# A change to a kernel

A Trainium2 kernel in Tile for eight cores. Each change is traced through the code before it is run; then its result is given, and at the end why.

## The inputs

From the reference program:

~~~python
kernel_name = 'mk_conv_seq_d1_conv_nchw512_be1c3b'
_drawn_inputs = setup_float32
def setup_float32(seed: int = 0):
    np.random.seed(seed)
    _w = jnp.asarray
    def _rec_inputs():
        import jax
        import jax.numpy as jnp
        _gk = jax.random.key(0)
        x = 7.22e-05 + 1 * jax.random.normal(jax.random.fold_in(_gk, 1), (16, 512, 32, 32), jnp.float32)
        return x
    x = _rec_inputs()
    def _L0_conv_setup():
        import jax, jax.numpy as jnp
        import numpy as np
        EPS_W = 0.0001
        EPS_PIX = 1e-08
        B_CONTRIB = 0.3
        def normalize_weight(w, eps=EPS_W):
            O = w.shape[0]
            fan_in = w.size // O
            wf = w.reshape(O, fan_in)
            n = jnp.linalg.norm(wf, axis=1, keepdims=True)
            alpha = np.float32(np.sqrt(1.0 / fan_in, dtype=np.float32))
            return (wf / (eps + alpha * n)).reshape(w.shape)
        def pixnorm(x, eps=EPS_PIX):
            return x / jnp.sqrt(jnp.mean(x * x, axis=-1, keepdims=True) + eps)
        key = jax.random.key(0)
        k1, k2, k3 = jax.random.split(key, 3)
        B, C, H, W = (16, 512, 32, 32)
        x = jax.random.normal(k1, (B, C, H, W), dtype=jnp.float32)
        w_proj = jax.random.normal(k2, (3 * C, C, 1, 1), dtype=jnp.float32)
        w_out = jax.random.normal(k3, (C, C, 1, 1), dtype=jnp.float32)
        return {'x': x, 'w_proj': w_proj, 'w_out': w_out}
    _L0_conv_all = _L0_conv_setup()
    _L0_conv_in = {k: v for k, v in _L0_conv_all.items() if k in ('w_proj', 'w_out', )}
    del _L0_conv_all
    return {
        "x": x,
        "L0_conv_w_proj": _L0_conv_in["w_proj"],
        "L0_conv_w_out": _L0_conv_in["w_out"],
    }
def setup_float32(seed=0):
    import zlib
    import numpy as np
    out = dict(_drawn_inputs(seed))
    spreads = {}
    factors = {}
    for name, (base, spread) in spreads.items():
        noise = np.random.default_rng([zlib.crc32(name.encode()), seed]).standard_normal(out[name].shape)
        drawn = base * np.exp(spread * noise) if base else spread * noise
        out[name] = jnp.asarray(drawn.astype(out[name].dtype))
    for name, factor in factors.items():
        out[name] = (out[name] * factor).astype(out[name].dtype)
    return out
def setup_inputs():
    return {k: jnp.asarray(v).astype(jnp.bfloat16) for k, v in setup_float32(0).items()}
~~~

## The kernel

This version passes the check below.

~~~python
import heapq
import math
from collections import deque
from concourse import mybir, bass
from concourse.libnrt import PhysicalAddress, get_dma_mask_from_physical, logical_to_physical_core_id
from concourse.masks import make_identity
BF = mybir.dt.bfloat16
F32 = mybir.dt.float32
ACT = mybir.ActivationFunctionType
ALU = mybir.AluOpType
ET = mybir.EngineType
AX = mybir.AxisListType
NB, CT, NP, NQ, N = 2, 4, 4, 4, 1024
WIN, NST, NMM = 2, 2, 4
HOR, SLACK, BAL, YU = 9.0, 1600.0, 5000.0, 2.2
ORDER = [(0, p, q) for p in range(2) for q in range(NQ)]
ORDER += [(0, p, q) for p in range(2, NP) for q in range(2)]
ORDER += [(0, 2, 2), (0, 2, 3), (1, 0, 0), (0, 3, 2), (1, 1, 0), (0, 3, 3), (1, 0, 1), (1, 2, 0), (1, 3, 0)]
ORDER += [(1, p, 1) for p in range(1, NP)] + [(1, p, q) for q in range(2, NQ) for p in range(NP)]
EPS_W, EPS_PIX, B_C = 1e-4, 1e-8, 0.3
A_C = 1.0 - B_C
DIV = math.sqrt(A_C * A_C + B_C * B_C)
def input_shard_spec():
    return {"x": (("core_a", "core_b", "hbm"), None, None, None)}
def kernel(tc, ins, outs):
    nc = tc.nc
    x, wp, wo, out = ins["x"], ins["L0_conv_w_proj"], ins["L0_conv_w_out"], outs[0]
    PE, V, S, G = nc.tensor, nc.vector, nc.scalar, nc.gpsimd
    xv = x[:, :, :, :].rearrange("b (t p) h w -> b p t (h w)", p=128)
    ov = out[:, :, :, :].rearrange("b (t p) h w -> b t p (h w)", p=128)
    ovr = out[:, :, :, :].rearrange("(r b) c h w -> b r c (h w)", b=NB)
    wpv = wp[:, :, :, :].rearrange("(p e t d) c u v -> e d p t (c u v)", p=NP, e=2, t=3, d=64)
    wov = wo[:, :, :, :].rearrange("(t p) c u v -> p t (c u v)", p=128)
    events = [(0, 0, 4, 0, 512), (0, 0, 4, 512, 512), (1, 0, 4, 0, 256), (1, 0, 4, 256, 256), (1, 0, 4, 512, 256),
              (1, 0, 2, 768, 256), (1, 2, 2, 768, 256)]
    from contextlib import ExitStack
    with ExitStack() as es:
        pool = lambda name, bufs, **k: es.enter_context(tc.tile_pool(name=name, bufs=bufs, **k))
        cp = pool("const", 1)
        dp = pool("dram", 1, space=bass.MemoryType.DRAM)
        wk = pool("work", 3)
        qkp = pool("qk", 6)
        ppool = pool("probs", 5)
        ps_s = pool("ps_s", NST, space=bass.MemoryType.PSUM)
        ps_m = pool("ps_m", NMM, space=bass.MemoryType.PSUM)
        land = [dp.tile([7, nt, 128, nf], BF, name=f"land{i}") for i, (b, t0, nt, f0, nf) in enumerate(events)]
        ys = [cp.tile([128, nt, nf], BF, name=f"y{i}") for i, (b, t0, nt, f0, nf) in enumerate(events)]
        cc = es.enter_context(tc.collective(
            replica_groups=[list(range(8))], shared_outs=[l[:] for l in land], sems=len(events)))
        es.enter_context(tc.manual_schedule(engines={ET.PE, ET.Pool, ET.DVE, ET.Activation}))
        wr = cp.tile([128, NP, 3, 512], BF, name="wr")
        wor = cp.tile([128, CT, 512], BF, name="wor")
        xs = [cp.tile([128, CT, N], BF, name=f"x{b}") for b in range(NB)]
        for e, q in ((0, nc.sync), (1, nc.scalar)):
            q.dma_start(out=wr[e * 64:e * 64 + 64, 0], in_=wpv[e][:, 0])
        for f, q in ((0, nc.sync), (512, nc.scalar)):
            q.dma_start(out=xs[0][:, :, f:f + 512], in_=xv[0][:, :, f:f + 512])
        for p in range(1, NP):
            for e in range(2):
                nc.sync.dma_start(out=wr[e * 64:e * 64 + 64, p], in_=wpv[e][:, p])
        nc.sync.dma_start(out=wor[:], in_=wov)
        nc.sync.dma_start(out=xs[1][:], in_=xv[1])
        ident = cp.tile([128, 128], BF, name="ident")
        make_identity(nc, ident[:])
        epsc = cp.tile([128, 1], F32, name="epsc")
        G.memset(epsc[:], EPS_PIX)
        S.preload_act_table_set("natural_log_exp_and_others")
        warm = cp.tile([128, 512], BF, name="warm")
        V.memset(warm[:], 0.0)
        pw = ps_s.tile([128, 2, 2, 256], F32, name="st")
        for i in range(10):
            PE.matmul(pw[:, i % 2].rearrange("p a b -> p (a b)"), warm[:, 0:128], warm[:], start=True, stop=True)
        ev, seq = [], [0]
        free, ready = dict(ACT=0.0, DVE=0.0, POOL=0.0), dict(ACT=[], DVE=[], POOL=[])
        done, mm, nm = {}, [0.0] * NMM, [0]
        def push(t, chain):
            if chain:
                seq[0] += 1
                heapq.heappush(ev, (t, seq[0], chain))
        def drain_events(t):
            while True:
                best = (ev[0][0], "") if ev else (1e30, "")
                for eng, q in ready.items():
                    while q and q[0][3][0] is None:
                        heapq.heappop(q)
                    if q:
                        best = min(best, (max(free[eng], q[0][4]), eng)) if len(q) == 1 else \
                            min(best, (max(free[eng], min(z[4] for z in q)), eng))
                if best[0] > t:
                    return
                if best[1] == "":
                    t0, _, chain = heapq.heappop(ev)
                    opts, mark = chain[0][:2]
                    if isinstance(opts, (int, float)):
                        push(t0 + opts, chain[1:])
                        continue
                    prio = chain[0][2] if len(chain[0]) > 2 else 1
                    box = [chain]
                    for o in opts:
                        seq[0] += 1
                        heapq.heappush(ready[o[0]], (prio, seq[0], o, box, t0))
                    continue
                now, eng = best
                prio, _, (_, dur, emit), box, t0 = heapq.heappop(ready[eng])
                chain, box[0] = box[0], None
                e = free[eng] = max(now, t0) + dur
                emit()
                if chain[0][1] is not None:
                    chain[0][1](e)
                push(e + 60, chain[1:])
        def dn(*name):
            return lambda e: done.__setitem__(name, e + 100)
        def fr(*name):
            k = nm[0] % NMM
            nm[0] += 1
            mm[k] = 1e17
            def mark(e):
                mm[k] = e + 60
                if name:
                    done[name] = e + 100
            return mark
        wnorm = cp.tile([128, 16], F32, name="wnorm")
        wscale = cp.tile([128, 16], F32, name="wscale")
        wT = [cp.tile([128, CT, 384], BF, name=f"wT{p}") for p in range(NP)]
        woT = [cp.tile([128, CT, 128], BF, name=f"woT{c}") for c in range(CT)]
        def w_prep(srcs, col, mul, names, t0):
            n, left, ws_ = len(srcs), [len(srcs)], wscale[:, col:col + len(srcs)]
            def square(i, act):
                sq = wk.tile([128, 512], BF, name="wsq")
                acc = wnorm[:, col + i:col + i + 1]
                if act:
                    S.activation(sq[:], srcs[i], ACT.Square, accum_out=acc)
                else:
                    V.scalar_tensor_tensor(out=sq[:], in0=srcs[i], scalar=1.0, in1=srcs[i], op0=ALU.mult, op1=ALU.mult,
                                           accum_out=acc)
            def root():
                S.activation(ws_, wnorm[:, col:col + n], ACT.Ln)
                S.activation(ws_, ws_, ACT.Exp, scale=0.5)
            def inv():
                V.tensor_scalar(ws_, ws_, EPS_W * math.sqrt(512.0), 1.0 / mul, op0=ALU.add, op1=ALU.mult)
                V.reciprocal(ws_, ws_)
            def scale(i):
                scaled[names[i]] = wk.tile([128, 512], BF, name="ws", bufs=6)
                V.tensor_scalar(scaled[names[i]][:], srcs[i], wscale[:, col + i:col + i + 1], None, op0=ALU.mult)
            def last(e):
                left[0] -= 1
                if not left[0]:
                    push(e + 60, [([("ACT", 200, root)], None), ([("DVE", 200, inv)], None)] +
                         [([("DVE", 260, lambda i=i: scale(i))], dn("s", *names[i])) for i in range(n)])
            for i in range(n):
                push(t0, [([("ACT", 620, lambda i=i: square(i, True)), ("DVE", 600, lambda i=i: square(i, False))], last)])
        scaled = {}
        def w_transpose(name, dst):
            pt = ps_m.tile([128, CT, 128], BF, name="pt", tag="mm")
            for c in range(CT):
                PE.transpose(pt[:, c, :], scaled[name][:, c * 128:c * 128 + 128], ident[:])
            return [([("DVE", 331, lambda: V.tensor_copy(dst, pt[:])), ("ACT", 500, lambda: S.copy(dst, pt[:]))], fr(*name), 0)]
        qkv = {}
        def qkv_proj(b, p, t):
            if t == 0:
                d = dict(
                    raw=wk.tile([128, 8, 384], BF, name="raw"), ve=qkp.tile([128, 8, 2, 65], BF, name="ve"),
                    qkT=qkp.tile([128, 2, N], BF, name="qkT"), ms=wk.tile([128, 8, 6], F32, name="ms"),
                    r=wk.tile([128, 8, 6], BF, name="r"), qkn=wk.tile([128, 8, 256], BF, name="qkn"))
                qkv[b, p] = d
                G.memset(d["ve"][:, :, :, 64:65], 1.0)
            d = qkv[b, p]
            raw, ms, r = d["raw"], d["ms"], d["r"]
            pm = ps_m.tile([128, 384], F32, name="pm", tag="mm")
            for c in range(CT):
                PE.matmul(pm[:], xs[b][:, c, t * 128:t * 128 + 128], wT[p][:, c, :], start=c == 0, stop=c == CT - 1)
            chain = [([("DVE", 465, lambda: V.tensor_copy(raw[:, t, :], pm[:])),
                       ("ACT", 500, lambda: S.copy(raw[:, t, :], pm[:]))], fr(), 0)]
            if t % 2:
                two = raw[:, t - 1:t + 1, :]
                sq = [None]
                def square(act):
                    sq[0] = wk.tile([128, 2, 384], BF, name="sq")
                    if act:
                        S.activation(sq[0][:], two, ACT.Square)
                    else:
                        G.tensor_tensor(sq[0][:], two, two, op=ALU.mult)
                chain.append(([("ACT", 750, lambda: square(True)), ("POOL", 1600, lambda: square(False))], None))
                chain.append(([("DVE", 865, lambda: V.tensor_reduce(
                    ms[:, t - 1:t + 1, :], sq[0][:].rearrange("p t (s d) -> p t s d", d=64), axis=AX.X, op=ALU.add))],
                    dn("R", b, p, t)))
            if t % 4 == 3:
                hs = slice(t - 3, t + 1)
                rw = raw[:, hs, :].rearrange("p t (s d) -> p t s d", d=64)
                def root():
                    ln = wk.tile([128, 4, 6], F32, name="ln")
                    S.activation(ln[:], ms[:, hs, :], ACT.Ln, bias=epsc[:, 0:1], scale=1.0 / 64)
                    S.activation(r[:, hs, :], ln[:], ACT.Exp, scale=-0.5)
                def qk_(eng):
                    eng.tensor_tensor(d["qkn"][:, hs, :].rearrange("p t (s d) -> p t s d", d=64), rw[:, :, 0:4, :],
                                      r[:, hs, 0:4].unsqueeze(3).to_broadcast([128, 4, 4, 64]), op=ALU.mult)
                def v_():
                    G.tensor_tensor(d["ve"][:, hs, :, 0:64], rw[:, :, 4:6, :],
                                    r[:, hs, 4:6].unsqueeze(3).to_broadcast([128, 4, 2, 64]), op=ALU.mult)
                chain.append(([("ACT", 400, root)], None))
                chain.append(([("POOL", 1900, lambda: qk_(G)), ("DVE", 1140, lambda: qk_(V))], dn("A", b, p, t)))
                chain.append(([("POOL", 1000, v_)], dn("V", b, p, t // 4)))
            return chain
        def qkv_transpose(b, p, h):
            d = qkv[b, p]
            pt = ps_m.tile([128, 2, 512], BF, name="pt", tag="mm")
            for s_ in range(2):
                for i in range(4):
                    PE.transpose(pt[:, s_, i * 128:i * 128 + 128], d["qkn"][:, h * 4 + i, s_ * 128:s_ * 128 + 128], ident[:])
            return [([("DVE", 600, lambda: V.tensor_copy(d["qkT"][:, :, h * 512:h * 512 + 512], pt[:])),
                  ("ACT", 960, lambda: S.copy(d["qkT"][:, :, h * 512:h * 512 + 512], pt[:]))], fr("T", b, p, h), 0)]
        probs = {}
        def scores(u, jj):
            b, p, q = u
            if jj == 0:
                probs[u] = ppool.tile([128, 4, 2, 2, 256], BF, name="P")
            qkT = qkv[b, p]["qkT"]
            st = ps_s.tile([128, 2, 2, 256], F32, name="st")
            for k in range(2):
                j = 2 * jj + k
                for e in range(2):
                    sl = slice(e * 64, e * 64 + 64)
                    PE.matmul(st[:, e, k, :], qkT[sl, 1, j * 128:j * 128 + 128], qkT[sl, 0, q * 256:q * 256 + 256],
                              start=True, stop=True)
            return st
        def exps(u, jj, st):
            S.activation(probs[u][:, jj], st[:], ACT.Exp, scale=0.125)
        oall = {}
        oT = [cp.tile([128, NQ, NP, 256], BF, name=f"oT{b}") for b in range(NB)]
        po_ = {}
        def av(u, j0=0, j1=8):
            b, p, q = u
            P, ve = probs[u], qkv[b, p]["ve"]
            if j0 == 0:
                po_[u] = ps_m.tile([128, 2, 2, 65], F32, name="po", tag="mm"), fr("AV", u)
            po, mark = po_[u]
            for e in range(2):
                for i in range(2):
                    for j in range(j0, j1):
                        PE.matmul(po[:, i, e, :], P[:, j // 2, e, j % 2, i * 128:i * 128 + 128], ve[:, j, e, :],
                                  start=(j == 0 if j1 - j0 == 8 else j == e == i == 0),
                                  stop=(j == 7 if j1 - j0 == 8 else j == 7 and e == i == 1))
            if j1 < 8:
                return []
            def norm():
                oall[u] = wk.tile([128, 2, 2, 64], BF, name="oall", bufs=5)
                rl = wk.tile([128, 2, 2], F32, name="rl")
                V.reciprocal(rl[:], po[:, :, :, 64])
                V.tensor_tensor(oall[u][:], po[:, :, :, 0:64], rl[:].unsqueeze(3).to_broadcast([128, 2, 2, 64]), op=ALU.mult)
            return [([("DVE", 450, norm)], mark, 0)]
        def o_transpose(us):
            pt = ps_m.tile([128, len(us), 256], BF, name="pt", tag="mm")
            for k, u in enumerate(us):
                for i in range(2):
                    PE.transpose(pt[:, k, i * 128:i * 128 + 128], oall[u][:, i].rearrange("p e d -> p (e d)"), ident[:])
            b, p, q = us[0]
            if len(us) == 1:
                dst, src = oT[b][:, q, p, :], pt[:, 0, :]
            elif us[1][2] == q:
                dst, src = oT[b][:, q, p:p + 2, :], pt[:]
            else:
                dst, src = oT[b][:, q:q + 2, p, :], pt[:]
            m = fr()
            def mark(e):
                m(e)
                for u in us:
                    done["OT", u] = e + 100
            return [([("DVE", 70 + 131 * len(us), lambda: V.tensor_copy(dst, src)),
                      ("ACT", 130 + 215 * len(us), lambda: S.copy(dst, src))], mark, 0)]
        pm_ = {}
        def out_proj(b, q, ch, p0=0, p1=NP):
            if p0 == 0:
                pm_[b, q, ch] = ps_m.tile([128, 2, 256], F32, name="pm", tag="mm"), fr("Y", b, q, ch)
            pm, mark = pm_[b, q, ch]
            for c in range(2):
                for p in range(p0, p1):
                    PE.matmul(pm[:, c, :], woT[2 * ch + c][:, p, :], oT[b][:, q, p, :], start=p == 0 and (p1 - p0 == NP or c == 0),
                              stop=p == NP - 1 and (p1 - p0 == NP or c == 1))
            if p1 < NP:
                return []
            for n, (eb, t0, nt, f0, nf) in enumerate(events):
                if eb == b and t0 <= 2 * ch < t0 + nt and f0 <= q * 256 < f0 + nf:
                    break
            dst = ys[n][:, 2 * ch - t0:2 * ch - t0 + 2, q * 256 - f0:q * 256 - f0 + 256]
            def res():
                V.scalar_tensor_tensor(out=dst, in0=xs[b][:, 2 * ch:2 * ch + 2, q * 256:q * 256 + 256], scalar=A_C / DIV,
                                       in1=pm[:], op0=ALU.mult, op1=ALU.add)
            chain = [([("DVE", 598, res)], mark, 0)]
            if 2 * ch + 2 == t0 + nt and q * 256 + 256 == f0 + nf:
                m0 = mark
                chain[0] = (chain[0][0], lambda e: (m0(e), print("EVENT", n, e, flush=True)), 0)
                if n < len(events) - 2:
                    chain.append(([("POOL", 500, lambda: send(n))], None))
                    chain.append((10000 if n < 2 else 6000, None))
                    chain.append(([("POOL", 500, lambda: receive(n))], None))
                elif n == len(events) - 1:
                    chain.append(([("POOL", 500, last_pieces)], None))
            return chain
        first = [True]
        def store_own(n, q):
            b, t0, nt, f0, nf = events[n]
            q.dma_start(out=ov[b, t0:t0 + nt, :, f0:f0 + nf].rearrange("t p f -> p t f"), in_=ys[n][:])
        def store_others(n, q, arm):
            b, t0, nt, f0, nf = events[n]
            ld, sem = land[n], cc.sems[n]
            tot = 0
            for rr in range(1, 8):
                ph = logical_to_physical_core_id(arm.logical + rr, 0)
                tot += get_dma_mask_from_physical(ph, arm.pa.phys).bit_count()
            cc.wait_inc(sem, tot, acquire=[ld[:]])
            q.dma_start(out=ovr[b, 1:8, t0 * 128:(t0 + nt) * 128, f0:f0 + nf], in_=ld.rearrange("r t p f -> r (t p) f"))
        def remote(n, arm):
            r = arm.logical % 8
            pa = PhysicalAddress.from_phys(logical_to_physical_core_id(arm.logical - r, 0))
            mask = get_dma_mask_from_physical(arm.pa.phys, pa.phys)
            cc.remote_dma(land[n][r - 1].rearrange("t p f -> p t f"), ys[n][:], remote_sem=cc.sems[n],
                          pid=pa.pnc, routing_id=pa.rid, dma_engine_mask=mask)
        def send(n):
            for arm in tc.SwitchCoreId([ET.Pool, ET.SP], n=128):
                if arm.logical % 8 == 0:
                    if first[0]:
                        cc.wait_entry_barrier(synchronizes=[land[n][:]])
                    store_own(n, nc.sync)
                else:
                    remote(n, arm)
            first[0] = False
        def receive(n):
            for arm in tc.SwitchCoreId([ET.Pool, ET.SP], n=128):
                if arm.logical % 8 == 0:
                    store_others(n, nc.sync, arm)
        def last_pieces():
            n = len(events) - 2
            for arm in tc.SwitchCoreId([ET.Pool, ET.SP, ET.Activation], n=128):
                if arm.logical % 8 == 0:
                    store_own(n, nc.sync)
                    store_own(n + 1, nc.scalar)
                    store_others(n, nc.sync, arm)
                    store_others(n + 1, nc.scalar, arm)
                else:
                    remote(n, arm)
                    remote(n + 1, arm)
        units = ORDER
        pos = {u: n for n, u in enumerate(units)}
        first_use = {}
        for n, (b, p, q) in enumerate(units):
            first_use.setdefault((b, p), n)
        work = []
        def add(urg, cost, needs, name, emit):
            work.append((urg, len(work), cost, needs, name, emit))
        for (b, p), n in first_use.items():
            if b == 0:
                for t in range(3):
                    add(n - 8.0, 264, [("s", "w", p, t)], ("w", p, t),
                        lambda p=p, t=t: w_transpose(("w", p, t), wT[p][:, :, t * 128:t * 128 + 128]))
            for t in range(8):
                add(n - 6 + 0.4 * t - 9 * (n == 0), 790, [("w", p, t) for t in range(3)], ("A", b, p, t),
                    lambda b=b, p=p, t=t: qkv_proj(b, p, t))
            for h in range(2):
                add(n - 2.5 - 9 * (n == 0), 528, [("A", b, p, 4 * h + 3)], ("T", b, p, h), lambda b=b, p=p, h=h: qkv_transpose(b, p, h))
        for c in range(CT):
            add(13, 264, [("s", "wo", c)], ("wo", c), lambda c=c: w_transpose(("wo", c), woT[c][:]))
        end = units[-1]
        for n, u in enumerate(units):
            b, p, q = u
            need = [("V", b, p, 0), ("V", b, p, 1)]
            if u == end:
                add(n + 1.5, 792, [("P3", u)] + need, ("AVA", u), lambda u=u: av(u, 0, 6))
                add(n + 1.6, 264, [("P", u)], ("AVB", u), lambda u=u: av(u, 6, 8))
            else:
                add(n + 1.6, 1056, [("P", u)] + need, ("AV", u), lambda u=u: av(u))
        pairs = [[(0, p, q), (0, p, q + 1)] for p in range(NP) for q in (0, 2)]
        pairs += [[(1, p, q), (1, p + 1, q)] for q in range(NQ) for p in (0, 2)]
        pairs[-1:] = [[u] for u in pairs[-1]]
        for us in pairs:
            add(max(pos[u] for u in us) + 2.6, 132 * len(us), [("AV", u) for u in us], ("OT", us), lambda us=us: o_transpose(us))
        for b in range(NB):
            for q in range(NQ):
                last = max(pos[b, p, q] for p in range(NP))
                for ch in range(2):
                    w = [("wo", c) for c in range(2 * ch, 2 * ch + 2)]
                    f = lambda *a, b=b, q=q, ch=ch: out_proj(b, q, ch, *a)
                    if (b, q) == (1, NQ - 1):
                        add(last + 1.55, 788, [("OT", (b, p, q)) for p in range(NP - 1)] + w, ("YA", b, q, ch), lambda f=f: f(0, NP - 1))
                        add(last + 3.2, 263, [("OT", (b, NP - 1, q))], ("YB", b, q, ch), lambda f=f: f(NP - 1, NP))
                    else:
                        add(last + YU, 1050, [("OT", (b, p, q)) for p in range(NP)] + w, ("Y", b, q, ch), f)
        work.sort(key=lambda w: w[:2])
        st_free, ns, backlog, act_end = [0.0] * NST, 0, [0], [0.0]
        tiles = deque((u, jj) for u in units for jj in range(4))
        for p, t0 in enumerate((3500.0, 7000.0, 22000.0, 40000.0)):
            w_prep([wr[:, p, t_, :] for t_ in range(3)], 3 * p, 1.0, [("w", p, t_) for t_ in range(3)], t0)
        w_prep([wor[:, c, :] for c in range(CT)], 12, B_C / DIV, [("wo", c) for c in range(CT)], 55000.0)
        t = 5000.0
        while work or tiles:
            drain_events(t)
            cur = pos[tiles[0][0]] if tiles else 99
            def start(need):
                return max([done.get(z, 1e18) for z in need], default=0.0)
            def pick(t, cur):
                for i, w in enumerate(work):
                    if w[0] > cur + HOR:
                        break
                    if start(w[3]) <= t and (w[4][0] in ("AVB", "YB") or mm[nm[0] % NMM] <= t):
                        return i
                return None
            if tiles:
                n, tl = 0, list(tiles)[:WIN]
                for i, (u, jj) in enumerate(tl):
                    b, p, q = u
                    need = [("T", b, p, 0), ("T", b, p, 1)]
                    if jj == 0 and pos[u] >= 5:
                        need.append(("AV", units[pos[u] - 5]))
                    if start(need) <= t and st_free[(ns + i) % NST] <= t + 108:
                        n += 1
                    else:
                        break
                hungry = max(act_end[0] - t, 0) + 904 * backlog[0] < SLACK
                rem = sum(w[2] for w in work) + (263 + 108) * len(tiles)
                want = min(len(tl), WIN if rem > 904 * len(tiles) + BAL else 1)
                if n >= want and (hungry or pick(t, cur) is None):
                    t += 108
                    for i in range(n):
                        u, jj = tiles.popleft()
                        print("MODEL", 4, t, "S", u, jj, flush=True)
                        st = scores(u, jj)
                        t += 263
                        backlog[0] += 1
                        def mark(e, u=u, jj=jj, k=ns % NST):
                            st_free[k] = e + 100
                            backlog[0] -= 1
                            act_end[0] = e
                            if jj >= 2:
                                done["P3" if jj == 2 else "P", u] = e + 150
                        st_free[ns % NST] = 1e17
                        ns += 1
                        push(t + 150, [([("ACT", 904, lambda u=u, jj=jj, st=st: exps(u, jj, st))], mark, 0)])
                    t += 108
                    continue
            best = pick(t, cur)
            if best is None:
                t += 25
                if t > 1e6:
                    raise RuntimeError(f"no work can start: {[w[4] for w in work[:8]]} {tiles}")
                continue
            urg, _, cost, needs, name, emit = work.pop(best)
            print("MODEL", dict(w=4, wo=4, A=4, T=8, AV=32, AVA=24, AVB=8, OT=2 * (len(name[1]) if name[0] == "OT" else 0), Y=8, YA=6, YB=2)[name[0]], t, name, flush=True)
            t += cost
            push(t + 60, emit())
        drain_events(1e9)
~~~

## The check

Each version is built for the chip and then run in the instruction-level simulator with its race detector on. The run must end, and the outputs must be finite and agree with the reference within bounds. A version can fail by a data race, a semaphore race, a deadlock, NaN or inf, wrong values, a read of memory that it has not written, or a refusal by the build. The simulator fills memory that was never written with NaN and refuses most reads of bytes that still belong to an earlier tile. Tile gives a tile its slot at its first write; tiles of one tag take their slots in the order in which the code first writes them, while other ready work may be reordered; a deadlock over slots is found when the kernel is built.

## Change 1, to the kernel above

~~~diff
--- before.py
+++ after.py
@@ -18,6 +18,7 @@
 ORDER += [(0, 2, 2), (0, 2, 3), (1, 0, 0), (0, 3, 2), (1, 1, 0), (0, 3, 3), (1, 0, 1), (1, 2, 0), (1, 3, 0)]
 ORDER += [(1, p, 1) for p in range(1, NP)] + [(1, p, q) for q in range(2, NQ) for p in range(NP)]
 EPS_W, EPS_PIX, B_C = 1e-4, 1e-8, 0.3
+SAFE = 160.0
 A_C = 1.0 - B_C
 DIV = math.sqrt(A_C * A_C + B_C * B_C)
 def input_shard_spec():
@@ -39,8 +40,8 @@
         cp = pool("const", 1)
         dp = pool("dram", 1, space=bass.MemoryType.DRAM)
         wk = pool("work", 3)
-        qkp = pool("qk", 6)
-        ppool = pool("probs", 5)
+        qkp = pool("qk", 8)
+        ppool = pool("probs", 4)
         ps_s = pool("ps_s", NST, space=bass.MemoryType.PSUM)
         ps_m = pool("ps_m", NMM, space=bass.MemoryType.PSUM)
         land = [dp.tile([7, nt, 128, nf], BF, name=f"land{i}") for i, (b, t0, nt, f0, nf) in enumerate(events)]
@@ -126,7 +127,7 @@
         def w_prep(srcs, col, mul, names, t0):
             n, left, ws_ = len(srcs), [len(srcs)], wscale[:, col:col + len(srcs)]
             def square(i, act):
-                sq = wk.tile([128, 512], BF, name="wsq")
+                sq = wk.tile([128, 512], BF, name="wsq", bufs=1)
                 acc = wnorm[:, col + i:col + i + 1]
                 if act:
                     S.activation(sq[:], srcs[i], ACT.Square, accum_out=acc)
@@ -140,7 +141,7 @@
                 V.tensor_scalar(ws_, ws_, EPS_W * math.sqrt(512.0), 1.0 / mul, op0=ALU.add, op1=ALU.mult)
                 V.reciprocal(ws_, ws_)
             def scale(i):
-                scaled[names[i]] = wk.tile([128, 512], BF, name="ws", bufs=6)
+                scaled[names[i]] = wk.tile([128, 512], BF, name="ws", bufs=4)
                 V.tensor_scalar(scaled[names[i]][:], srcs[i], wscale[:, col + i:col + i + 1], None, op0=ALU.mult)
             def last(e):
                 left[0] -= 1
@@ -155,13 +156,67 @@
             for c in range(CT):
                 PE.transpose(pt[:, c, :], scaled[name][:, c * 128:c * 128 + 128], ident[:])
             return [([("DVE", 331, lambda: V.tensor_copy(dst, pt[:])), ("ACT", 500, lambda: S.copy(dst, pt[:]))], fr(*name), 0)]
+        safe = [cp.tile([128, 32], BF, name=f"safe{b}") for b in range(NB)]
+        for b in range(NB):
+            G.memset(safe[b][:], 1.0)
+        ones = cp.tile([128, 1], BF, name="ones")
+        G.memset(ones[:], 1.0)
+        bad = [cp.tile([1, 1], mybir.dt.int32, name=f"bad{b}") for b in range(NB)]
+        bad_reg = {}
+        def flag(b):
+            pf = ps_m.tile([1, 32], F32, name="pf", tag="mm")
+            PE.matmul(pf[:], ones[:], safe[b][:], start=True, stop=True)
+            def low():
+                lo = wk.tile([1, 1], F32, name="lo")
+                V.tensor_reduce(lo[:], pf[:], axis=AX.X, op=ALU.min)
+                V.tensor_scalar(bad[b][:], lo[:], 127.5, None, op0=ALU.is_lt)
+            return [([("DVE", 200, low)], fr("F", b), 0)]
+        def load_flag(b):
+            bad_reg[b] = nc.values_load(bad[b][0:1, 0:1], engines=[ET.PE, ET.Activation, ET.DVE])
+            done["FL", b] = 0.0
+            return []
+        def guard(us, name):
+            done[name] = 0.0
+            with tc.If(bad_reg[us[0][0]] > 0):
+                for u in us:
+                    attention_with_max(u)
+            return []
+        def attention_with_max(u):
+            b, p, q = u
+            qkT, ve = qkv[b, p]["qkT"], qkv[b, p]["ve"]
+            for i0 in (q * 256, q * 256 + 128):
+                of = wk.tile([128, 128], BF, name="of", bufs=1)
+                for e in range(2):
+                    sl = slice(e * 64, e * 64 + 64)
+                    st = ps_s.tile([128, 2, 512], F32, name="st")
+                    for k in range(2):
+                        PE.matmul(st[:, k, :], qkT[sl, 0, i0:i0 + 128], qkT[sl, 1, k * 512:k * 512 + 512], start=True, stop=True)
+                    mx = wk.tile([128, 4], F32, name="mx", bufs=1)
+                    V.tensor_reduce(mx[:, 0:1], st[:].rearrange("p a b -> p (a b)"), axis=AX.X, op=ALU.max)
+                    V.tensor_scalar(mx[:, 1:2], mx[:, 0:1], -0.125, None, op0=ALU.mult)
+                    pr = wk.tile([128, 1024], BF, name="pr", bufs=1)
+                    S.activation(pr[:], st[:].rearrange("p a b -> p (a b)"), ACT.Exp, bias=mx[:, 1:2], scale=0.125,
+                                 accum_out=mx[:, 2:3])
+                    pt = ps_m.tile([128, 8, 128], BF, name="pt", tag="mm")
+                    for j in range(8):
+                        PE.transpose(pt[:, j, :], pr[:, j * 128:j * 128 + 128], ident[:])
+                    prT = wk.tile([128, 8, 128], BF, name="prT", bufs=1)
+                    V.tensor_copy(prT[:], pt[:])
+                    po = ps_m.tile([128, 64], F32, name="po", tag="mm")
+                    for j in range(8):
+                        PE.matmul(po[:], prT[:, j, :], ve[:, j, e, 0:64], start=j == 0, stop=j == 7)
+                    V.reciprocal(mx[:, 3:4], mx[:, 2:3])
+                    V.tensor_scalar(of[:, e * 64:e * 64 + 64], po[:], mx[:, 3:4], None, op0=ALU.mult)
+                pt = ps_m.tile([128, 128], BF, name="pt", tag="mm")
+                PE.transpose(pt[:], of[:], ident[:])
+                V.tensor_copy(oT[b][:, q, p, i0 - q * 256:i0 - q * 256 + 128], pt[:])
         qkv = {}
         def qkv_proj(b, p, t):
             if t == 0:
                 d = dict(
                     raw=wk.tile([128, 8, 384], BF, name="raw"), ve=qkp.tile([128, 8, 2, 65], BF, name="ve"),
                     qkT=qkp.tile([128, 2, N], BF, name="qkT"), ms=wk.tile([128, 8, 6], F32, name="ms"),
-                    r=wk.tile([128, 8, 6], BF, name="r"), qkn=wk.tile([128, 8, 256], BF, name="qkn"))
+                    r=wk.tile([128, 8, 6], BF, name="r"), qkn=wk.tile([128, 8, 256], BF, name="qkn", bufs=2))
                 qkv[b, p] = d
                 G.memset(d["ve"][:, :, :, 64:65], 1.0)
             d = qkv[b, p]
@@ -191,13 +246,20 @@
                     ln = wk.tile([128, 4, 6], F32, name="ln")
                     S.activation(ln[:], ms[:, hs, :], ACT.Ln, bias=epsc[:, 0:1], scale=1.0 / 64)
                     S.activation(r[:, hs, :], ln[:], ACT.Exp, scale=-0.5)
+                def check():
+                    c1 = wk.tile([128, 8, 4], F32, name="c1")
+                    c2 = wk.tile([128, 8, 4], BF, name="c2")
+                    G.tensor_tensor(c1[:], ms[:, :, 0:4], r[:, :, 0:4], op=ALU.mult)
+                    G.tensor_tensor(c1[:], c1[:], r[:, :, 0:4], op=ALU.mult)
+                    G.tensor_scalar(c2[:], c1[:], SAFE, None, op0=ALU.is_le)
+                    G.tensor_tensor(safe[b][:], safe[b][:], c2[:].rearrange("p t s -> p (t s)"), op=ALU.mult)
                 def qk_(eng):
                     eng.tensor_tensor(d["qkn"][:, hs, :].rearrange("p t (s d) -> p t s d", d=64), rw[:, :, 0:4, :],
                                       r[:, hs, 0:4].unsqueeze(3).to_broadcast([128, 4, 4, 64]), op=ALU.mult)
                 def v_():
                     G.tensor_tensor(d["ve"][:, hs, :, 0:64], rw[:, :, 4:6, :],
                                     r[:, hs, 4:6].unsqueeze(3).to_broadcast([128, 4, 2, 64]), op=ALU.mult)
-                chain.append(([("ACT", 400, root)], None))
+                chain.append(([("ACT", 400, root)], None if t < 7 else lambda e: push(e + 60, [([("POOL", 500, check)], dn("C", b, p))])))
                 chain.append(([("POOL", 1900, lambda: qk_(G)), ("DVE", 1140, lambda: qk_(V))], dn("A", b, p, t)))
                 chain.append(([("POOL", 1000, v_)], dn("V", b, p, t // 4)))
             return chain
@@ -373,6 +435,20 @@
         pairs[-1:] = [[u] for u in pairs[-1]]
         for us in pairs:
             add(max(pos[u] for u in us) + 2.6, 132 * len(us), [("AV", u) for u in us], ("OT", us), lambda us=us: o_transpose(us))
+        groups = [[(0, p, q) for p in range(NP) for q in (h, h + 1)] for h in (0, 2)]
+        groups += [[(1, p, q) for p in range(NP)] for q in range(NQ)]
+        groups[-1:] = [groups[-1][:-1], groups[-1][-1:]]
+        for b in range(NB):
+            first_y = min(max(pos[u] for u in g) for g in groups if g[0][0] == b)
+            add(first_y - 1, 60, [("C", b, p) for p in range(NP)], ("F", b), lambda b=b: flag(b))
+            add(first_y - 0.5, 100, [("F", b)], ("FL", b), lambda b=b: load_flag(b))
+        gate = {}
+        for n, g in enumerate(groups):
+            last = max(pos[u] for u in g)
+            for u in g:
+                gate[u] = ("G", n)
+            add(last + (1.5 if n == len(groups) - 2 else YU - 0.1), 100, [("OT", u) for u in g] + [("FL", g[0][0])], ("G", n),
+                lambda g=g, n=n: guard(g, ("G", n)))
         for b in range(NB):
             for q in range(NQ):
                 last = max(pos[b, p, q] for p in range(NP))
@@ -380,10 +456,10 @@
                     w = [("wo", c) for c in range(2 * ch, 2 * ch + 2)]
                     f = lambda *a, b=b, q=q, ch=ch: out_proj(b, q, ch, *a)
                     if (b, q) == (1, NQ - 1):
-                        add(last + 1.55, 788, [("OT", (b, p, q)) for p in range(NP - 1)] + w, ("YA", b, q, ch), lambda f=f: f(0, NP - 1))
-                        add(last + 3.2, 263, [("OT", (b, NP - 1, q))], ("YB", b, q, ch), lambda f=f: f(NP - 1, NP))
+                        add(last + 1.55, 788, [gate[b, 0, q]] + w, ("YA", b, q, ch), lambda f=f: f(0, NP - 1))
+                        add(last + 3.2, 263, [gate[b, NP - 1, q]], ("YB", b, q, ch), lambda f=f: f(NP - 1, NP))
                     else:
-                        add(last + YU, 1050, [("OT", (b, p, q)) for p in range(NP)] + w, ("Y", b, q, ch), f)
+                        add(last + YU, 1050, [gate[b, 0, q]] + w, ("Y", b, q, ch), f)
         work.sort(key=lambda w: w[:2])
         st_free, ns, backlog, act_end = [0.0] * NST, 0, [0], [0.0]
         tiles = deque((u, jj) for u in units for jj in range(4))
@@ -400,7 +476,7 @@
                 for i, w in enumerate(work):
                     if w[0] > cur + HOR:
                         break
-                    if start(w[3]) <= t and (w[4][0] in ("AVB", "YB") or mm[nm[0] % NMM] <= t):
+                    if start(w[3]) <= t and (w[4][0] in ("AVB", "YB", "FL", "G") or mm[nm[0] % NMM] <= t):
                         return i
                 return None
             if tiles:
@@ -408,8 +484,8 @@
                 for i, (u, jj) in enumerate(tl):
                     b, p, q = u
                     need = [("T", b, p, 0), ("T", b, p, 1)]
-                    if jj == 0 and pos[u] >= 5:
-                        need.append(("AV", units[pos[u] - 5]))
+                    if jj == 0 and pos[u] >= 4:
+                        need.append(("AV", units[pos[u] - 4]))
                     if start(need) <= t and st_free[(ns + i) % NST] <= t + 108:
                         n += 1
                     else:
@@ -443,7 +519,7 @@
                     raise RuntimeError(f"no work can start: {[w[4] for w in work[:8]]} {tiles}")
                 continue
             urg, _, cost, needs, name, emit = work.pop(best)
-            print("MODEL", dict(w=4, wo=4, A=4, T=8, AV=32, AVA=24, AVB=8, OT=2 * (len(name[1]) if name[0] == "OT" else 0), Y=8, YA=6, YB=2)[name[0]], t, name, flush=True)
+            print("MODEL", dict(w=4, wo=4, A=4, T=8, AV=32, AVA=24, AVB=8, F=1, FL=0, G=0, OT=2 * (len(name[1]) if name[0] == "OT" else 0), Y=8, YA=6, YB=2)[name[0]], t, name, flush=True)
             t += cost
             push(t + 60, emit())
         drain_events(1e9)
~~~

### Trace

1. Hunks in order.
- `SAFE = 160.0` is added.
- `qkp` goes from 6 to 8 slots and `ppool` from 5 to 4.
- `wsq` goes to 1 buffer, `ws` from 6 to 4, `qkn` from 3 to 2.
- New tiles are `safe`, `ones` and `bad`. New functions are `flag` (one `mm` bank, PE then DVE), `load_flag`, `guard` (a `tc.If`) and `attention_with_max` (tags `st` and `mm`, and six work tiles).
- `check` runs on Pool after `root` at t = 7.
- Work items F, FL and G are added, and Y, YA and YB now need `gate`.
- `pick` exempts FL and G from the `mm` slot test.
- The scores' AV distance becomes 4.

2. Space, since the pools look nearly full. Bytes per partition before: const 83332, work 48304, qk 6 × 6176 = 37056, probs 5 × 8192 = 40960, together 209652. The resizes add 12352 and remove 8192 + 2048 + 2048 + 4096, giving 205620. New tiles: safe 128, ones 2, bad 8, lo 12, c1 384, c2 192, of 256, mx 16, pr 2048, prT 2048, about 5094. The total is near 210714, plus roughly 260 of padding. The Trainium skill's SBUF page leaves about 208 KiB = 212992 after the descriptor scratch, so about 2 KB remains.

3. PSUM: `st` at `[128, 2, 512]` F32 is 4096 bytes, the same two banks as before. `pt` at `[128, 8, 128]` BF is 2048 bytes. Two times two plus four is eight banks.

4. Flag arithmetic. `safe` starts at 1.0 from a Pool memset. `check` multiplies in `c2`, read from `ms[:, :, 0:4]` and `r[:, :, 0:4]`, 32 values that the items up to t = 7 have written by then. `ms*r*r` is about 64, below 160. The matmul `ones[128,1]` by `safe[128,32]` gives 128 in each column, and 128 < 127.5 is false, so `bad` is 0. All Pool operands lie in SBUF, and the PSUM reader is VectorE. The branch is not meant to be taken with this data.

5. Names: does `load_flag` come after the write of `bad`? FL needs `("F", b)`, which `fr("F", b)` sets only after `low` has been emitted. G needs FL, so `bad_reg` exists. All four F needs come from `dn("C", b, p)`. Order of names holds.

6. `ws` with 4 slots: scale 4 (p = 1, second) needs the transpose of scale 0. Set p = 0 starts at 3500 and p = 1 at 7000; the `("w", 0, t)` items have urgency -8 and go early. Later sets start at 22000, 40000 and 55000, long after their predecessors' transposes can start. `wsq` has one writer per tile and no later reader, so a single slot merely serialises.

7. `qkn` with 2 slots: block k needs the transposes of block k-2. The tight case is (1,3), n = 20, with A urgency from 14.0, against (1,1), n = 16, with T urgency 13.5. T sorts first. `probs` with 4 slots matches `units[pos[u] - 4]`. With eight `qk` slots there are eight (b, p) blocks, so the fallback still finds `qkT` and `ve` alive.

8. The If block and its slots. `manual_schedule` covers PE, Pool, DVE and Activation, so program order on those engines is the emission order of this Python. An If block is a discrete unit: nothing outside it can be interleaved with its contents. Inside, each `u` makes four `st` tiles and ten `mm` tiles, going round the 2-slot and 4-slot rings repeatedly. Question: when `guard` emits, has every earlier tile of those tags had its reader emitted?

9. Readers are deferred. Scores write `st` at once, but `exps` is pushed: `push(t + 150, [([("ACT", 904, ...` and runs only when `drain_events` reaches it. `backlog` counts exactly the `st` tiles whose `exps` is not yet emitted. `guard` never calls `drain_events` and tests neither `backlog` nor `st_free`.

10. When is G picked? While tiles remain, scores go first if `n >= want and (hungry or ...)`. Group 0 ends at (0,3,1), position 11, so its G has urgency 13.1; group 1 ends at (0,3,3), position 17; groups 2 and 3 end in batch 1's units. All have score tiles still to come. If not hungry, `max(act_end - t, 0) + 904 * backlog >= 1600`; the ACT remainder is at most about 904, so `backlog` is at least 1. If G is picked because `n < want`, a slot is commonly held at `1e17`, again an unemitted `exps`; a running one with backlog 0 is also possible. So not every guard meets this, but over several guards a backlog of zero each time is unlikely.

11. The same holds for `mm`. `pick` waives `mm[nm[0] % NMM] <= t` for "G", and that test would cover only one slot anyway. A pending `pm`, `pt` or `po` whose DVE or ACT copy sits in `ready` keeps `mm[k] = 1e17`. The block needs all four slots.

12. Follow one case. One `st` tile X has its matmuls emitted and its `exps` not. `guard` emits the block; its `st` tiles likely need X's slot, which is released only after X's `exps`. That `exps` is appended on Activation after the block. Activation inside the block waits at `S.activation(pr[:], st...)` for PE's matmuls, and PE waits for X's slot. The cycle closes. A pending `po` gives the same through DVE: `V.tensor_copy(prT...)` stands before the pending `norm`.

13. Does the untaken branch save it? Slots are assigned at build for the block's instructions whatever the flag is, and a slot deadlock is found there, before any simulated value.

14. Remaining places. `st[:, k, :]` is 512 fp32 in one bank; `po` accumulates alone in its bank with j = 0 as start. The last group, `[(1,3,3)]`, has no scores pending. `gate` is defined for every unit. The `values_load` and If internals are not printed.

15. Weighing: space fits narrowly and the flag's values and names hold. The one open fault is that `guard` opens a block which recycles `st` and `mm` while earlier tiles' readers are emitted only after it. It depends on model timing at each guard, but several guards fall amid live scores. The forecast is a slot deadlock found at the build.

Verdict before the run: it deadlocks (chance of passing: 20 in 100).

### Result

The version deadlocked.

~~~text
concourse.bass_interp.DeadlockException: Deadlock detected!
Tile pt_1887 (needed by I-1877, BassTileConditionalBlock from kernel.py::180) is waiting for a slot of tag 'mm' of pool 'ps_m' (bufs=4); only 1 of that tag's slots is held (by pm_1870), but this control-flow block can't start until as many are free as its body uses.
If the tiles on a line above must be live at the same time, raise bufs= for their tag or give some of them another tag.
Core 0, ins I-2902, InstTensorCopy from kernel.py::227 deadlocked waiting for instruction I-1877, BassTileConditionalBlock from kernel.py::180 to start in instruction I-2902
Core 0, ins I-2904, InstMatmult from kernel.py::339 deadlocked waiting for instruction I-2005, InstTensorCopy from kernel.py::212 to complete in instruction I-2904
Core 0, ins I-2904, InstMatmult from kernel.py::339 deadlocked waiting for instruction I-1941, InstTensorCopy from kernel.py::212 to complete in instruction I-2904
Core 0, ins I-2904, InstMatmult from kernel.py::339 deadlocked waiting for instruction I-2900, InstMatmult from kernel.py::211 to start in instruction I-2904
Core 0, ins I-2904, InstMatmult from kernel.py::339 deadlocked waiting for instruction I-1877, BassTileConditionalBlock from kernel.py::180 to start in instruction I-2904
Core 0, ins I-2905, InstMatmult from kernel.py::339 deadlocked waiting for instruction I-2900, InstMatmult from kernel.py::211 to start in instruction I-2905
Core 0, ins I-2905, InstMatmult from kernel.py::339 deadlocked waiting for instruction I-2904, InstMatmult from kernel.py::339 to start in instruction I-2905
Core 0, ins I-2906, InstMatmult from kernel.py::339 deadlocked waiting for 
~~~

## Trying a fix

Steps 8 to 12, step 11 above all, found it. The block is I-1877, line 180; it needs the `mm` slot of `pm_1870`. The message says that I-2902, a copy at line 227, waits for the block to start, likely that tile's deferred reader. The message is cut.

~~~diff
--- before.py
+++ after.py
@@ -178,4 +178,8 @@
         def guard(us, name):
             done[name] = 0.0
+            until = t
+            while backlog[0]:
+                until += 25
+                drain_events(until)
             with tc.If(bad_reg[us[0][0]] > 0):
                 for u in us:
@@ -198,15 +202,15 @@
                     S.activation(pr[:], st[:].rearrange("p a b -> p (a b)"), ACT.Exp, bias=mx[:, 1:2], scale=0.125,
                                  accum_out=mx[:, 2:3])
-                    pt = ps_m.tile([128, 8, 128], BF, name="pt", tag="mm")
+                    pt = ps_s.tile([128, 8, 128], BF, name="st")
                     for j in range(8):
                         PE.transpose(pt[:, j, :], pr[:, j * 128:j * 128 + 128], ident[:])
                     prT = wk.tile([128, 8, 128], BF, name="prT", bufs=1)
                     V.tensor_copy(prT[:], pt[:])
-                    po = ps_m.tile([128, 64], F32, name="po", tag="mm")
+                    po = ps_s.tile([128, 64], F32, name="st")
                     for j in range(8):
                         PE.matmul(po[:], prT[:, j, :], ve[:, j, e, 0:64], start=j == 0, stop=j == 7)
                     V.reciprocal(mx[:, 3:4], mx[:, 2:3])
                     V.tensor_scalar(of[:, e * 64:e * 64 + 64], po[:], mx[:, 3:4], None, op0=ALU.mult)
-                pt = ps_m.tile([128, 128], BF, name="pt", tag="mm")
+                pt = ps_s.tile([128, 128], BF, name="st")
                 PE.transpose(pt[:], of[:], ident[:])
                 V.tensor_copy(oT[b][:, q, p, i0 - q * 256:i0 - q * 256 + 128], pt[:])
~~~

The body now takes only `st` slots, so pending `mm` readers, and the two `YA` tiles held across the last guard until `YB`, cannot block it. Draining until `backlog` is zero puts every `exps` before the block. Inside, two slots suffice: each tile's readers precede the next tile but one. PSUM stays at eight banks. The risks are readers emitted ahead of PE work that frees `qkn` or `ws`, and unprinted If behaviour. Chance of passing: 77 in 100.

The patched version passed the check.

The run confirms that the block now gets its slots when the kernel is built; the patched version was not run on a chip. The patch cures the fault. Its body does take other slots than `st`, those of its own work tiles `of`, `mx`, `pr` and `prT`, but no code outside the body uses those tags. It gives up the four `mm` slots for the body, which shares two `st` slots, and lets deferred work come out in `guard` before later PE work. The drain and the tag moves were not tested apart, and by step 4 the body is not meant to be taken.

## Why change 1 failed

The rule that decides it is in the message: a control-flow block starts only when as many slots of a tag are free as its body uses for tiles that it writes first. With the engines' order fixed by `manual_schedule`, an earlier tile that holds a slot the body needs must therefore have its last reader emitted before the block. Here the message names `pm_1870` as the holder, and line 227 is the copy of `pm` in `qkv_proj`, which waits for the block.

In the original kernel a deferred copy such as that of `pm` was safe: no block whose body takes `mm` slots stood between writer and reader, and every bank-opening item passed the `mm` test.

On a chip. The build stops while the instructions are being ordered, so no program exists and nothing reaches a chip.

The trace in hindsight. Steps 11 and 12 decided it: a pending `mm` tile whose reader is emitted after the block, which needs all four `mm` slots.

Step 1's "six work tiles" is false: `attention_with_max` makes four (`of`, `mx`, `pr`, `prT`).

Step 12's "Activation inside the block waits" is false for this build: the message says the block itself "can't start" until the slots are free. Its leading case, an unemitted `exps` on `st`, is not what the message names; no run tested that variant alone, and the patched version drains `backlog` before the block.

Step 10's "unlikely" was a guess about model timing; the result shows at least one guard met a held slot, on `mm`. Step 13's answer about the untaken branch holds: the build counted the body's slots.

Step 14 looked at the last group for pending scores alone. By their urgencies the two `YA` tiles are likely held across that guard until `YB`, which needs it. With the body on `mm`, draining readers could not have freed those slots; the move to `st` removes that need.

To carry over. When a change puts a `tc.If` whose body takes tiles of shared tags into a hand-ordered emission, check at each place it can be emitted that every earlier tile holding slots it needs already has its last reader emitted. The block as a whole waits for those slots, whichever way the branch goes.
